# A change to a kernel

A Trainium2 kernel in raw Bass for eight cores. Each change is traced through the code before it is run; then its result is given, and at the end why.

## The inputs

From the reference program:

~~~python
kernel_name = 'mk_prb_d1_jaxref_2048_3ae323'
def setup_inputs(seed: int = 0):
    np.random.seed(seed)
    _w = jnp.asarray
    def _L0_attn_setup():
        import jax, jax.numpy as jnp
        import numpy as np
        import math
        HIDDEN = 2048
        NUM_HEADS = 16
        HEAD_SIZE = HIDDEN // NUM_HEADS
        BATCH = 2
        SEQ = 2048
        key = jax.random.key(seed)
        k_x, k_wq, k_bq, k_wo, k_bo = jax.random.split(key, 5)
        scale_in = 1.0 / math.sqrt(HIDDEN)
        return {'x': jax.random.normal(k_x, (BATCH, SEQ, HIDDEN), dtype=jnp.float32), 'Wqkv': jax.random.normal(k_wq, (HIDDEN, 3 * HIDDEN), dtype=jnp.float32) * scale_in, 'bqkv': jax.random.normal(k_bq, (3 * HIDDEN,), dtype=jnp.float32) * 0.01, 'Wo': jax.random.normal(k_wo, (HIDDEN, HIDDEN), dtype=jnp.float32) * scale_in, 'bo': jax.random.normal(k_bo, (HIDDEN,), dtype=jnp.float32) * 0.01}
    _L0_attn_in = _L0_attn_setup()
    def _L0_ffn_setup():
        import jax, jax.numpy as jnp
        import numpy as np
        QMAX = 127.0
        EPS = 1e-08
        def _quant_dequant(v, axis):
            scale = jnp.max(jnp.abs(v), axis=axis, keepdims=True) / QMAX
            scale = jnp.maximum(scale, EPS)
            q = jnp.clip(jnp.round(v / scale), -QMAX, QMAX)
            return q * scale
        def _ste(v, axis):
            return v + jax.lax.stop_gradient(_quant_dequant(v, axis) - v)
        key = jax.random.key(seed)
        k1, k2, k3 = jax.random.split(key, 3)
        H, I = (2048, 5632)
        x = jax.random.normal(k1, (4, 2048, H), dtype=jnp.float32)
        w_gate_up = jax.random.normal(k2, (2 * I, H), dtype=jnp.float32) * H ** (-0.5)
        w_down = jax.random.normal(k3, (H, I), dtype=jnp.float32) * I ** (-0.5)
        return {'x': x, 'w_gate_up': w_gate_up, 'w_down': w_down}
    _L0_ffn_in = _L0_ffn_setup()
    _d = {
        "L0_attn_x": _L0_attn_in["x"],
        "L0_attn_Wqkv": _L0_attn_in["Wqkv"],
        "L0_attn_bqkv": _L0_attn_in["bqkv"],
        "L0_attn_Wo": _L0_attn_in["Wo"],
        "L0_attn_bo": _L0_attn_in["bo"],
        "L0_ffn_w_gate_up": _L0_ffn_in["w_gate_up"],
        "L0_ffn_w_down": _L0_ffn_in["w_down"],
    }
    _x0 = _d["L0_attn_x"]
    _d["L0_attn_x"] = jax.random.normal(jax.random.fold_in(jax.random.key(seed), 1), (4, 4096, 2048), dtype=_x0.dtype)
    del _x0
    return _d
~~~

## The kernel

This version passes the check below. Parts that the changes do not touch are left out, as marked.

~~~python
import contextlib
import numpy as np
import ml_dtypes
import concourse.bass as bass
import concourse.mybir as mybir
from concourse.bass_utils import run_bass_kernel_spmd
F32 = mybir.dt.float32
F16 = mybir.dt.float16
BF16 = mybir.dt.bfloat16
AF = mybir.ActivationFunctionType
ALU = mybir.AluOpType
AX = mybir.AxisListType
B, S, D = 4, 4096, 2048
NH, HD = 16, 128
DFF = 5632
NCORE = 8
QSC = 1.0 / float(np.sqrt(128.0))
INV127 = float(np.float32(1.0 / 127.0))
EPS_LN = 1e-5
EPS_Q = 1e-8
NT = S // 128
OS = S // 2
ONT = OS // 128
NIC = DFF // 128
# ... lines 25 to 29 left out
RING = 6
NLEAD = RING * 8
NKQ = 16 * 8 + 16 * 4
NUNIT = NKQ + 4 * 32
NJOB = 16 + NR1
def proj_unit(u):
    if u < NLEAD:
        return u % RING, u // RING
    if u < 128:
        return RING + (u - NLEAD) // 8, (u - NLEAD) % 8
    if u < NKQ:
        return 16 + (u - 128) // 4, (u - 128) % 4
    return 32 + 4 * ((u - NKQ) // 32), (u - NKQ) % 32
def item_first(i):
    if i < RING:
        return i
    if i < 16:
        return NLEAD + 8 * (i - RING)
    if i < 32:
        return 128 + 4 * (i - 16)
    return NKQ + 32 * ((i - 32) // 4)
def item_end(i):
    if i < RING:
        return NLEAD - RING + i + 1
    if i < 16:
        return NLEAD + 8 * (i - RING + 1)
    if i < 32:
        return 128 + 4 * (i - 16 + 1)
    return NKQ + 32 * ((i - 32) // 4 + 1)
def proj_order():
    order = []
    u = 0
    for t in range(NT + 1):
        if t < NT:
            order.append(("ln", t))
        order += [("item", k) for k in {3: (0,), 4: (1, 2), 5: (3,), 6: (4, 5)}.get(t, ())]
        if t >= 1:
            order.append(("tr", t - 1))
            if t - 1 >= 3:
                n = (2, 1, 2, 1)[t % 4] if t < NT else NLEAD - u
                order += [("unit", u + i) for i in range(n)]
                u += n
    placed = RING
    turn = -1
    for u in range(NLEAD, NUNIT):
        while placed < 48 and u >= min(item_end(placed - RING) + 1, item_first(placed)):
            order.append(("item", placed))
            placed += 1
        order.append(("unit", u))
        while turn < NJOB and u >= NLEAD and (turn + 2) * (NUNIT - NLEAD) <= (u - NLEAD + 1) * (NJOB + 1):
            order.append(("turn", turn))
            turn += 1
    while turn < NJOB:
        order.append(("turn", turn))
        turn += 1
    return order
def stage_proj(nc, sem, T):
    const_ld = sem("const_ld")
    const_done = sem("const_done")
    x_ld = [sem(f"sa_xld{i}") for i in range(3)]
    bn_step = sem("sa_bn")
    stat_done = sem("sa_stat")
    sd_done = sem("sa_sd")
    rstd_done = sem("sa_rstd")
    coef_done = sem("sa_coef")
    norm_done = sem("sa_norm")
    tr_done = sem("sa_tr")
    tra_done = sem("sa_tra")
    trv_done = sem("sa_trv")
    w_ld = [sem(f"sa_wld{i}") for i in range(3)]
    w_cast = sem("sa_cast")
# ... lines 101 to 111 left out
    sx_st = sem("sa_sxst")
    order = proj_order()
    with contextlib.ExitStack() as es:
        def sb(name, shape, dt, **kw):
            return es.enter_context(nc.sbuf_tensor(name, shape, dt, **kw))
        xnT = sb("sa_xnT", [128, 16 * S], BF16)
        wst = [sb(f"sa_wst{i}", [128, 1024], F32) for i in range(3)]
        wqb = sb("sa_wqb", [128, RING * 2048], BF16)
        kq = [sb(f"sa_kq{i}", [128, 512], BF16) for i in range(4)]
        bvb = [sb(f"sa_bvb{i}", [128, 512], F32) for i in range(2)]
# ... lines 122 to 126 left out
        bn6 = sb("sa_bn6", [128, 2 * 24], F32)
        mv = sb("sa_mv", [128, 2 * NT], F32)
        sdv = sb("sa_sdv", [128, NT], F32)
        rstd = sb("sa_rstd_sb", [128, NT], F32)
        nmr = sb("sa_nmr", [128, NT], F32)
        am = sb("sa_am_sb", [128, NJOB], F32)
        rc = sb("sa_rc_sb", [128, NJOB], F32)
        ps = [es.enter_context(nc.psum_tensor(f"sa_ps{i}", [128, 512], F32))[:] for i in range(4)]
        pt2 = [es.enter_context(nc.psum_tensor(f"sa_pt{i}", [128, 1024], F32)) for i in range(2)]
# ... lines 136 to 138 left out
        def bank(u):
            return ps[u % 4] if u < NLEAD else ps[u % 8]
        def scale_of(j):
            return T.sx_all[:, j:j + 1] if j < 16 else T.s1_all[:, j - 16:j - 15]
        with nc.Block() as block:
            @block.sync
            def _(sync):
                for t in range(NT):
                    if t >= 3:
                        sync.wait_ge(norm_done, t - 2)
                    sync.dma_start(out=x3[t % 3], in_=T.x_in[t * 128:(t + 1) * 128, :]
                                   ).then_inc(x_ld[t % 3], 16)
                for j in range(NJOB):
                    if j < 2:
                        sync.wait_ge(norm_done, NT - 1 + j)
                    else:
                        sync.wait_ge(y_done, j - 1)
# ... lines 156 to 159 left out
            def _(gpsimd):
                def load_half(h):
                    gpsimd.dma_start(out=wst[h % 3][:],
                                     in_=T.wqkv[h // 2, :, (h % 2) * 1024:(h % 2 + 1) * 1024]
                                     ).then_inc(w_ld[h % 3], 16)
                for h in range(3):
                    load_half(h)
                for what, k in order:
                    if what == "item":
                        for h in (2 * k, 2 * k + 1):
                            if h + 3 < 96:
                                gpsimd.wait_ge(w_cast, h + 1)
                                load_half(h + 3)
                    elif what == "unit":
                        item, blk = proj_unit(k)
                        if k < NKQ:
                            gpsimd.wait_ge(kq_done, k + 1)
                            dst = T.kT_st if item < 16 else T.qT_st
                            n = item % 16
                            dst = dst[n * 128:(n + 1) * 128, blk * 512:(blk + 1) * 512]
                        else:
                            v = (item - 32) // 4
                            gpsimd.wait_ge(v_done, k - NKQ + 1)
                            dst = T.v_r[blk, :, 4 * v:4 * v + 4, :]
# ... lines 184 to 188 left out
                        gpsimd.dma_start(out=dst, in_=kq[k % 4][:]).then_inc(out_st[k % 4], 16)
                        if k in (NLEAD, NLEAD + 1):
                            v = k - NLEAD
                            gpsimd.dma_start(out=bvb[v][:],
                                             in_=bass.AP(T.bv_t, v * 512, [[0, 128], [1, 512]])
                                             ).then_inc(bv_ld[v], 16)
                    elif what == "turn" and k >= 0 and k < NJOB:
                        gpsimd.wait_ge(q_done, k + 1)
                        dst = (T.qx_st[k * 128:(k + 1) * 128, :] if k < 16
# ... lines 198 to 209 left out
            def _(tensor):
                tensor.wait_ge(const_ld, 16 * 3)
                for what, k in order:
                    if what == "tr":
                        tensor.wait_ge(norm_done, k + 1)
                        if k >= 2:
# ... lines 216 to 220 left out
                        mm.then_inc(tr_done, 1)
                    if what != "unit":
                        continue
                    u = k
                    item, blk = proj_unit(u)
                    first = u == item_first(item)
                    if not first:
                        tensor.wait_ge(w_cast, 2 * (item + (1 if u < NKQ else 4)))
                    if u < NLEAD and item == 0:
                        tensor.wait_ge(tra_done, 4 * (blk + 1))
                        tensor.wait_ge(trv_done, 4 * (blk + 1))
                    if 4 <= u < NLEAD + 4:
                        tensor.wait_ge(kq_done, u - 3)
                    elif u >= NLEAD + 8:
                        if u - 8 < NKQ:
                            tensor.wait_ge(kq_done, u - 7)
                        else:
                            tensor.wait_ge(v_done, u - 7 - NKQ)
                    for dc in range(16):
                        if first and u < NKQ and dc % 8 == 0:
                            tensor.wait_ge(w_cast, 2 * item + dc // 8 + 1)
                        if first and u >= NKQ and dc % 2 == 0:
                            tensor.wait_ge(w_cast, 2 * item + dc // 2 + 1)
                        if u < NKQ:
                            at = (item % RING) * 2048 + dc * 128
                            mm = tensor.matmul(bank(u), wqb[:, at:at + 128],
                                               xnT[:, dc * S + blk * 512: dc * S + (blk + 1) * 512],
                                               start=(dc == 0), stop=(dc == 15))
                        else:
                            at = ((item + dc // 4) % RING) * 2048 + (dc % 4) * 512
                            mm = tensor.matmul(bank(u),
                                               xnT[:, dc * S + blk * 128: dc * S + (blk + 1) * 128],
                                               wqb[:, at:at + 512],
                                               start=(dc == 0), stop=(dc == 15))
                    mm.then_inc(mm_done, 1)
            @block.scalar
            def _(scalar):
                scalar.dma_start(out=T.bq_sb[:], in_=T.bqkv2).then_inc(const_ld, 16)
                scalar.dma_start(out=T.ident[:], in_=T.ident_in).then_inc(const_ld, 16)
                scalar.dma_start(out=T.mk_sb[:], in_=T.masks_in).then_inc(const_ld, 16)
                scalar.wait_ge(const_done, 5)
                for what, k in order:
                    if what == "ln":
                        scalar.wait_ge(stat_done, k + 1)
                        scalar.activation(out=sdv[:, k:k + 1], in_=mv[:, 2 * k + 1:2 * k + 2],
                                          func=AF.Sqrt, bias=T.eps_c[:]).then_inc(sd_done, 1)
                        scalar.wait_ge(coef_done, k + 1)
                        if k >= 2:
                            scalar.wait_ge(tr_done, k - 1)
                        scalar.activation(out=xnb[k % 2][:], in_=x3[k % 3], func=AF.Identity,
                                          scale=rstd[:, k:k + 1], bias=nmr[:, k:k + 1]
                                          ).then_inc(norm_done, 1)
                    elif what == "tr":
                        scalar.wait_ge(tr_done, k + 1)
                        scalar.activation(out=xnT_r[:, 0:8, k * 128:(k + 1) * 128],
                                          in_=ptr[k % 2][:, 0:8, :], func=AF.Identity
                                          ).then_inc(tra_done, 1)
                    elif what == "unit" and k < NKQ:
                        item, blk = proj_unit(k)
                        col = 16 + item if item < 16 else item - 16
                        scalar.wait_ge(mm_done, k + 1)
                        if k >= 4:
                            scalar.wait_ge(out_st[k % 4], 16 * (k // 4))
                        scalar.activation(out=kq[k % 4][:], in_=bank(k), func=AF.Identity,
                                          scale=1.0 if item < 16 else QSC,
                                          bias=T.bqs_sb[:, col:col + 1]).then_inc(kq_done, 1)
                    elif what == "turn":
                        if 0 <= k < NJOB:
                            scalar.wait_ge(rc_done, k + 1)
                            if k >= 2:
                                scalar.wait_ge(q_done, k - 1)
                            scalar.activation(out=y16[k % 2], in_=xt[k % 2][:],
                                              func=AF.Identity, scale=rc[:, k:k + 1],
                                              bias=T.m16_c[:]).then_inc(y_done, 1)
                        if k + 1 < 16:
                            t = k + 1
                            scalar.wait_ge(x_ld[t % 2], 16 * (11 + t // 2 + 1))
                            scalar.activation(out=xt[t % 2][:], in_=xt[t % 2][:],
                                              func=AF.Identity, scale=rstd[:, t:t + 1],
                                              bias=nmr[:, t:t + 1]).then_inc(n_done, 1)
            @block.vector
            def _(vector):
                vector.memset(T.ones_f[:], 1.0).then_inc(const_done, 1)
                vector.memset(T.eps_c[:], EPS_LN).then_inc(const_done, 1)
                vector.memset(T.m16_c[:], MAGIC16).then_inc(const_done, 1)
                vector.wait_ge(const_ld, 16 * 3)
                vector.tensor_scalar(out=T.bqs_sb[:, 0:16], in0=T.bq_sb[:, 0:16], scalar1=QSC,
                                     scalar2=None, op0=ALU.mult).then_inc(const_done, 1)
                vector.tensor_copy(out=T.bqs_sb[:, 16:32], in_=T.bq_sb[:, 16:32]
                                   ).then_inc(const_done, 1)
                for what, k in order:
                    if what == "ln":
                        vector.wait_ge(x_ld[k % 3], 16 * (k // 3 + 1))
                        s6 = (k % 2) * 24
                        for c in range(4):
                            vector.bn_stats(out=bn6[:, s6 + 6 * c:s6 + 6 * c + 6],
                                            in_=x3[k % 3][:, c * 512:(c + 1) * 512]
                                            ).then_inc(bn_step, 1)
                        vector.wait_ge(bn_step, 4 * (k + 1))
                        vector.bn_aggr(out=mv[:, 2 * k:2 * k + 2], in_=bn6[:, s6:s6 + 24]
                                       ).then_inc(stat_done, 1)
                        vector.wait_ge(sd_done, k + 1)
                        vector.reciprocal(out=rstd[:, k:k + 1], in_=sdv[:, k:k + 1]
                                          ).then_inc(rstd_done, 1)
                        vector.wait_ge(rstd_done, k + 1)
                        vector.scalar_tensor_tensor(out=nmr[:, k:k + 1], in0=mv[:, 2 * k:2 * k + 1],
                                                    scalar=-1.0, in1=rstd[:, k:k + 1],
                                                    op0=ALU.mult, op1=ALU.mult
                                                    ).then_inc(coef_done, 1)
                    elif what == "tr":
                        vector.wait_ge(tr_done, k + 1)
                        vector.tensor_copy(out=xnT_r[:, 8:16, k * 128:(k + 1) * 128],
                                           in_=ptr[k % 2][:, 8:16, :]).then_inc(trv_done, 1)
                    elif what == "item":
                        if k >= RING:
                            vector.wait_ge(mm_done, item_end(k - RING))
                        for h in (2 * k, 2 * k + 1):
                            at = (k % RING) * 2048 + (h % 2) * 1024
                            vector.wait_ge(w_ld[h % 3], 16 * (h // 3 + 1))
                            vector.tensor_copy(out=wqb[:, at:at + 1024], in_=wst[h % 3][:]
                                               ).then_inc(w_cast, 1)
                    elif what == "unit" and k >= NKQ:
                        item, blk = proj_unit(k)
                        v = (item - 32) // 4
                        vector.wait_ge(bv_ld[v % 2], 16 * (v // 2 + 1))
                        vector.wait_ge(mm_done, k + 1)
                        vector.wait_ge(out_st[k % 4], 16 * (k // 4))
                        vector.tensor_add(out=kq[k % 4][:], in0=bank(k), in1=bvb[v % 2][:]
                                          ).then_inc(v_done, 1)
                    elif what == "turn":
                        j = k + 1
                        if j < NJOB:
# ... lines 353 to 365 left out
                        if 0 <= k < NJOB:
# ... lines 367 to 369 left out
                            else:
                                vector.wait_ge(tr_done, NT - 1 + k)
                            vector.tensor_scalar(out=xnb[k % 2][:], in0=y16[k % 2],
                                                 scalar1=-MAGIC16, scalar2=None, op0=ALU.add
                                                 ).then_inc(q_done, 1)
def pair_list():
    out = []
    for u in range(4 * NH):
        qb = u % 4
        out += [(u, 4 * qb + r, 128 * r) for r in range(4)]
        out += [(u, i, 0) for i in range(4 * qb)]
    return out
LEAD = 8
NU = 4 * NIC
NSTEP = LEAD + 4 * NU + 8
W2H = DFF // 2
W2C = W2H // 4
ROWP = 38
QLAG = 14
QW = 11 * 512
DB = [0, 1, 2, 3, 3, 2, 1, 0]
BUF = [0, 1, 0, 1, 1, 0, 1, 0]
NLOAD = [1, 1, 2, 2, 2, 2, 3, 3]
def w2_tick(s):
    t = s - LEAD
    return (t // ROWP, t % ROWP) if 0 <= t < 16 * ROWP else None
def stage_mix(nc, sem, T):
    qx_ld = [sem(f"sb_qxld{i}") for i in range(4)]
    head_ld = [sem("sb_ld0"), sem("sb_ld1")]
    s_done = sem("sb_s")
    exp_done = sem("sb_exp")
    mask_done = sem("sb_mask")
    sum_done = sem("sb_sum")
    pre_done = sem("sb_pre")
    pv_done = sem("sb_pv")
    otf_done = sem("sb_otf")
    den_done = sem("sb_den")
    row_done = sem("sb_row")
    d4_ld = sem("sb_d4ld")
    rcp_done = sem("sb_rcp")
    rc_st = sem("sb_rcst")
    rbs_ld = sem("sb_rbsld")
    ob_done = sem("sb_ob")
    ot_st = [sem("sb_st0"), sem("sb_st1")]
    sx_ld = sem("sc_sxld")
    half_done = sem("sc_half")
    w_ld = [[sem(f"sc_w{n}ld{i}") for i in range(2)] for n in "gu"]
    g_mm = sem("sc_gmm")
    u_mm = sem("sc_umm")
    gd_done = sem("sc_gd")
    th_done = sem("sc_th")
    m_done = sem("sc_m")
    h_done = sem("sc_h")
    ha_done = sem("sc_ha")
    run_done = sem("sc_run")
    h_st = [sem("sc_st0"), sem("sc_st1")]
    w2_ld = sem("sq_ld")
    am_step = sem("sq_am")
    rc_done = sem("sq_rc")
    y_done = sem("sq_y")
    q_done = sem("sq_q")
    qt_done = sem("sq_qt")
    wq_st = sem("sq_st")
    sc_st = sem("sq_scst")
    wo_ld = [sem("sc_wold0"), sem("sc_wold1")]
    wo_cast = sem("sc_wocast")
    bo_ld = sem("sd_bold")
    ot_ld = [sem("sd_otld0"), sem("sd_otld1")]
    wo_mm = sem("sd_mm")
# ... lines 439 to 463 left out
    NP = len(pairs)
    NUA = 4 * NH
    mask_count = [0]
    for u, i, _ in pairs:
        mask_count.append(mask_count[-1] + (1 if i >= 4 * (u % 4) else 0))
    unit_end = [g + 1 for g in range(NP) if g + 1 == NP or pairs[g + 1][0] != pairs[g][0]]
    ends = {g - 1: u for u, g in enumerate(unit_end)}
    def ended(s, late):
        return ends.get(s - late)
    def half_at(s):
        t = s - LEAD
        return (t // 4, (t // 2) % 2, t % 2) if 0 <= t < 4 * NU else None
    def unit_after(s, late):
        t = s - LEAD - late
        return t // 4 if t % 4 == 0 and 0 <= t < 4 * NU else None
    with contextlib.ExitStack() as es:
        def sb(name, shape, dt, **kw):
            return es.enter_context(nc.sbuf_tensor(name, shape, dt, **kw))
        def pp(name, cols):
            return es.enter_context(nc.psum_tensor(name, [128, cols], F32))
# ... lines 484 to 486 left out
        def f32(at, cols):
            return aux[:, at:at + cols]
        def b16(at, cols):
            return aux[:, at:at + cols // 2].bitcast(BF16)
# ... lines 491 to 494 left out
        KT = [wob[:, 4096 * i:4096 * (i + 1)] for i in range(2)]
        VN = [wob[:, 8192 + 4096 * i:8192 + 4096 * (i + 1)] for i in range(2)]
        QT = [wob[:, 16384 + OS * i:16384 + OS * (i + 1)] for i in range(2)]
# ... lines 498 to 530 left out
        d4 = sb("sb_d4", [128, 2 * 4], F32)
        r4 = sb("sb_r4", [128, 2 * 4], F32)
        am8 = sb("sq_am8", [128, 8], F32)
        am = sb("sq_am_sb", [128, 16], F32)
# ... lines 535 to 554 left out
        def pt_r(g, a, b):
            return pt[g % 4].rearrange("p (a c) -> p a c", a=2)[:, :, a:b]
        with nc.Block() as block:
            @block.sync
            def _(sync):
                def load_head(n):
                    bi = n % 2
                    sync.dma_start(out=QT[bi], in_=T.qT_st[n * 128:(n + 1) * 128, :]
                                   ).then_inc(head_ld[bi], 16)
                    sync.dma_start(out=KT[bi], in_=T.kT_st[n * 128:(n + 1) * 128, :]
                                   ).then_inc(head_ld[bi], 16)
                    sync.dma_start(out=VN[bi], in_=T.v_st[n]).then_inc(head_ld[bi], 16)
                def load_qx(b):
                    sync.dma_start(out=qxT_r[:, :, b * 512:(b + 1) * 512],
                                   in_=T.qx_st[b * 512:(b + 1) * 512, :],
                                   transpose=True).then_inc(qx_ld[b], 16)
                def load_w1(c, up):
                    w, r = (w1u, NIC + c) if up else (w1g, c)
                    sync.dma_start(out=w[c % 2].rearrange("p (h i) -> p h i", h=16),
                                   in_=T.w1q_st[r * 128:(r + 1) * 128, :],
                                   transpose=True).then_inc(w_ld[up][c % 2], 16)
                def load_otc(tt):
                    sync.dma_start(out=otc[tt % 2].rearrange("p (c q) -> p c q", c=16),
                                   in_=otT_r[:, :, tt * 128:(tt + 1) * 128]
                                   ).then_inc(ot_ld[tt % 2], 16)
                load_head(0)
                load_w1(0, 0)
                load_qx(0)
                load_w1(0, 1)
                sync.dma_start(out=sxb, in_=bass.AP(T.sxd_t, 0, [[0, 128], [1, OS]])
                               ).then_inc(sx_ld, 16)
                for b in range(1, 4):
                    load_qx(b)
                load_head(1)
                load_w1(1, 0)
                load_w1(1, 1)
                for s in range(NSTEP):
                    u = ended(s, 3)
                    if u is not None and u % 4 == 3 and u // 4 + 2 < NH:
                        sync.wait_ge(pv_done, unit_end[u])
                        load_head(u // 4 + 2)
                    u = unit_after(s, 4)
                    if u is not None and u % 4 == 3 and u // 4 + 2 < NIC:
                        sync.wait_ge(u_mm, u + 1)
                        load_w1(u // 4 + 2, 0)
                        load_w1(u // 4 + 2, 1)
                    tick = w2_tick(s)
                    if tick is not None and tick[1] in (23, 33):
                        n = 2 * tick[0] + (1 if tick[1] == 33 else 0)
                        sync.wait_ge(q_done, 4 * (n + 1))
                        if n >= 1:
                            sync.wait_ge(wq_st, 16 * n)
                        sync.dma_start(out=qnT.rearrange("p (i d) -> p i d", d=128), in_=qn,
                                       transpose=True).then_inc(qt_done, 16)
                    if s == NP + 18:
                        for i in range(2):
                            sync.wait_ge(ot_st[i], 16 * NUA // 2)
                        load_otc(0)
                        load_otc(1)
                    if s == NP + 4:
                        sync.wait_ge(y_done, 8 * 16)
                        sync.wait_ge(den_done, NUA)
                        sync.dma_start(out=wt[:, 0:D], in_=T.wo_in[0:128, :]
                                       ).then_inc(wo_ld[0], 16)
                        sync.dma_start(out=acc, in_=T.wo_in[128:256, :]
                                       ).then_inc(wo_ld[1], 16)
                    if s >= NP + 8 and (s - NP - 8) % 4 == 0:
                        k = (s - NP - 8) // 4 + 2
                        if k < 16:
                            sync.wait_ge(wo_cast, k - 1)
                            sync.dma_start(out=wt[:, 0:D] if k % 2 == 0 else acc,
                                           in_=T.wo_in[k * 128:(k + 1) * 128, :]
                                           ).then_inc(wo_ld[k % 2], 16)
                def load_h(ic):
                    sync.dma_start(out=hld[ic % 2], in_=T.hT_st[ic * 128:(ic + 1) * 128, 0:1024]
                                   ).then_inc(h_ld[ic % 2], 16)
                def load_w2q(v, q):
                    j = 4 * DB[v]
                    sync.dma_start(out=quarter[BUF[v]][q].rearrange("p (k x) -> p k x", k=4),
                                   in_=T.w2T_r[:, j:j + 4, q * 1408:(q + 1) * 1408]
                                   ).then_inc(w2q_ld[BUF[v]][q], 16)
                def load_s2(v):
                    sync.dma_start(out=sb2[BUF[v]],
                                   in_=bass.AP(T.s2d_t, DB[v] * 512, [[0, 128], [1, 512]])
                                   ).then_inc(s2_ld[BUF[v]], 16)
# ... lines 640 to 683 left out
            def _(tensor):
                for s in range(NSTEP):
# ... lines 686 to 707 left out
                    g = s - 2
                    if 0 <= g < NP:
                        u, i, c0 = pairs[g]
                        bi, n = (u // 4) % 2, 512 - c0
# ... lines 712 to 723 left out
                        mm.then_inc(pv_done, 1)
                    if s < NP:
                        u, i, c0 = pairs[s]
                        bi, n = (u // 4) % 2, 512 - c0
# ... lines 728 to 737 left out
                        mm.then_inc(s_done, 1)
                    u = ended(s, 3)
                    if u is not None:
                        tensor.wait_ge(pre_done, u + 1)
# ... lines 742 to 745 left out
                for u in range(4 * ONT):
# ... lines 747 to 757 left out
                    if u < 2:
                        tensor.wait_ge(gd_done, NU - 1 + u)
                    elif u < 4:
                        tensor.wait_ge(m_done, NU - 3 + u)
                    else:
# ... lines 763 to 768 left out
                def down(v, tt, q):
                    w2 = quarter[BUF[v]][q].rearrange("p (k i d) -> p k i d", k=4, i=11)
                    for i in range(11):
                        at = (tt * NIC + 11 * q + i) * 128
                        mm = tensor.matmul(pd[tt], qhT[:, at:at + 128], w2[:, :, i, :],
                                           start=(q == 0 and i == 0), stop=(q == 3 and i == 10))
                    return mm
# ... lines 776 to 796 left out
            def _(scalar):
                for s in range(NSTEP):
                    if s < NP:
                        u, i, c0 = pairs[s]
                        n = 512 - c0
# ... lines 802 to 805 left out
                        scalar.activation(out=pt_r(s, 0, n), in_=ssp_r[:, :, 0:n], func=AF.Exp
                                          ).then_inc(exp_done, 1)
                    u = ended(s, 2)
                    if u is not None:
                        scalar.wait_ge(pv_done, unit_end[u])
                        if u >= 3:
                            scalar.wait_ge(ob_done, u - 2)
                        scalar.activation(out=otf[u % 3], in_=pot[:], func=AF.Identity
                                          ).then_inc(otf_done, 1)
                    u = ended(s, 4)
                    if u is not None:
                        scalar.wait_ge(den_done, u + 1)
# ... lines 818 to 852 left out
                def load_h2(ic):
                    scalar.dma_start(out=hl2[ic % 2],
                                     in_=T.hT_st[ic * 128:(ic + 1) * 128, 1024:2048]
                                     ).then_inc(h2_ld[ic % 2], 16)
# ... lines 857 to 870 left out
            def _(vector):
# ... lines 872 to 875 left out
                for s in range(NSTEP):
                    g = s - 1
                    if 0 <= g < NP:
                        u, i, c0 = pairs[g]
                        n = 512 - c0
# ... lines 881 to 912 left out
                    u = unit_after(s, 4)
                    if u is not None:
                        c = u // 4
                        vector.wait_ge(u_mm, u + 1)
                        vector.wait_ge(gd_done, u + 1)
                        if u >= 1:
                            vector.wait_ge(h_done, u)
                        vector.scalar_tensor_tensor(
                            out=m, in0=pu[u % 2][:], scalar=T.s1_all[:, NIC + c:NIC + c + 1],
                            in1=gd[u % 2], op0=ALU.mult, op1=ALU.mult).then_inc(m_done, 1)
                    u = unit_after(s, 5)
                    if u is not None:
                        c, tb = u // 4, u % 4
                        vector.wait_ge(th_done, u + 1)
                        vector.wait_ge(m_done, u + 1)
                        if tb == 0 and c >= 2:
                            vector.wait_ge(h_st[c % 2], 16 * (c // 2))
                            vector.wait_ge(ha_done, 4 * (c - 1))
                        vector.scalar_tensor_tensor(
                            out=hb[c % 2][:, tb * 512:(tb + 1) * 512], in0=th, scalar=1.0,
                            in1=m, op0=ALU.add, op1=ALU.mult).then_inc(h_done, 1)
                    u = unit_after(s, 7)
                    if u is not None:
                        cs = slice((u % 4) * 512, (u % 4 + 1) * 512)
                        vector.wait_ge(ha_done, u + 1)
                        vector.wait_ge(run_done, max(1, u - 2))
                        vector.tensor_max(out=run[:, cs], in0=ha, in1=run[:, cs]
                                          ).then_inc(run_done, 1)
                    u = ended(s, 8)
                    if u is not None:
                        b4 = (u % 2) * 4
                        vector.wait_ge(d4_ld, 16 * (u + 1))
                        if u >= 2:
                            vector.wait_ge(rc_st, 16 * (u - 1))
                        vector.reciprocal(out=r4[:, b4:b4 + 4], in_=d4[:, b4:b4 + 4]
                                          ).then_inc(rcp_done, 1)
                    u = ended(s, 14)
                    if u is not None:
                        vector.wait_ge(rbs_ld, 16 * (u + 1))
                        vector.wait_ge(otf_done, u + 1)
                        if u >= 2:
                            vector.wait_ge(ot_st[u % 2], 16 * (u // 2))
                        vector.tensor_mul(out=otb[u % 2], in0=otf[u % 3], in1=rbs
                                          ).then_inc(ob_done, 1)
                    tick = w2_tick(s)
                    if tick is not None:
                        j, p = tick
                        k = p - 4 if 4 <= p < 8 else p - 8 if 12 <= p < 16 else None
                        if k is not None:
                            if p == 4:
                                vector.wait_ge(w2_ld, 16 * (3 * j + 1))
                            if p == 12:
                                vector.wait_ge(w2_ld, 16 * (3 * j + 2))
                            vector.reduce_max(out=am8[:, k:k + 1],
                                              in_=wt[:, (k % 4) * W2C:(k % 4 + 1) * W2C],
                                              axis=AX.X, apply_absolute_value=True
                                              ).then_inc(am_step, 1)
                        if p == 16:
                            vector.wait_ge(am_step, 10 * j + 8)
                            vector.reduce_max(out=am[:, j:j + 1], in_=am8[:], axis=AX.X
                                              ).then_inc(am_step, 1)
                            vector.wait_ge(am_step, 10 * j + 9)
                            vector.tensor_scalar(out=sc[:, j:j + 1], in0=am[:, j:j + 1],
                                                 scalar1=INV127, scalar2=EPS_Q, op0=ALU.mult,
                                                 op1=ALU.max).then_inc(am_step, 1)
# ... lines 978 to 981 left out
                        if k is not None:
# ... lines 983 to 986 left out
                            vector.tensor_scalar(out=qn[:, (k % 4) * W2C:(k % 4 + 1) * W2C],
                                                 in0=y16[k % 2], scalar1=-MAGIC16,
                                                 scalar2=None, op0=ALU.add).then_inc(q_done, 1)
                    if s >= NP + 8 and (s - NP - 8) % 4 == 0:
                        k = (s - NP - 8) // 4
                        if k < 16:
                            if k == 0:
                                vector.wait_ge(pv_done, NP)
                                vector.wait_ge(sum_done, NP)
                            if k == 12:
                                vector.wait_ge(wq_st, 16 * 32)
# ... lines 998 to 1089 left out
                        vector.wait_ge(out_st[i], 16 * (u // 2))
                    vector.scalar_tensor_tensor(out=fd[i], in0=pd[tt],
                                                scalar=T.sh_all[:, tok:tok + 1], in1=sb2[BUF[v]],
                                                op0=ALU.mult, op1=ALU.mult).then_inc(fd_done, 1)
                    vector.wait_ge(fd_done, u + 1)
                    vector.wait_ge(t1_done, u + 1)
                    vector.tensor_add(out=fd[i], in0=ab[i], in1=fd[i]).then_inc(ob_fin, 1)
            @block.gpsimd
            def _(gpsimd):
                def load_w2(j, half):
                    gpsimd.dma_start(out=wt, in_=T.w2_in[j * 128:(j + 1) * 128,
                                                            half * W2H:(half + 1) * W2H]
                                     ).then_inc(w2_ld, 16)
                for s in range(NSTEP):
                    u = unit_after(s, 6)
                    if u is not None:
                        c, tb = u // 4, u % 4
                        if tb == 3:
                            gpsimd.wait_ge(h_done, u + 1)
                            gpsimd.dma_start(out=T.hT_st[c * 128:(c + 1) * 128, :],
                                             in_=hb[c % 2]).then_inc(h_st[c % 2], 16)
                    u = ended(s, 4)
                    if u is not None:
                        b4 = (u % 2) * 4
                        gpsimd.wait_ge(row_done, u + 1)
                        if u >= 2:
                            gpsimd.wait_ge(rcp_done, u - 1)
                        gpsimd.dma_start(out=d4[:, b4:b4 + 4], in_=dnr).then_inc(d4_ld, 16)
                    u = ended(s, 8)
                    if u is not None:
                        b4 = (u % 2) * 4
                        gpsimd.wait_ge(rcp_done, u + 1)
                        gpsimd.dma_start(out=bass.AP(T.dnd_t, u * 512, [[4, 128], [1, 4]]),
                                         in_=r4[:, b4:b4 + 4]).then_inc(rc_st, 16)
                    u = ended(s, 10)
                    if u is not None:
                        gpsimd.wait_ge(rc_st, 16 * (u + 1))
                        if u >= 1:
                            gpsimd.wait_ge(ob_done, u)
                        gpsimd.dma_start(out=rbs,
                                         in_=bass.AP(T.dnd_t, u * 512, [[0, 128], [1, 512]])
                                         ).then_inc(rbs_ld, 16)
                    u = ended(s, 15)
                    if u is not None:
                        n, qb = u // 4, u % 4
                        gpsimd.wait_ge(ob_done, u + 1)
                        gpsimd.dma_start(out=T.otT[n * 128:(n + 1) * 128,
                                                   qb * 512:(qb + 1) * 512],
                                         in_=otb[u % 2]).then_inc(ot_st[u % 2], 16)
                    tick = w2_tick(s)
                    if tick is not None:
                        j, p = tick
                        if p == 0 and j == 0:
                            load_w2(0, 0)
                        if p == 8:
                            gpsimd.wait_ge(am_step, 10 * j + 4)
                            load_w2(j, 1)
                        if p == 17:
                            gpsimd.wait_ge(rc_done, j + 1)
                            gpsimd.dma_start(out=bass.AP(T.s2d_t, j * 128, [[1, 128]]),
                                             in_=sc[:, j:j + 1]).then_inc(sc_st, 16)
                        if p == 21:
                            gpsimd.wait_ge(y_done, 8 * j + 4)
                            load_w2(j, 0)
                        if p in (25, 35):
                            half = 1 if p == 25 else 0
                            gpsimd.wait_ge(qt_done, 16 * (2 * j + 2 - half))
                            gpsimd.dma_start(out=T.w2T_st[j, :, half * W2H:(half + 1) * W2H],
                                             in_=qnT).then_inc(wq_st, 16)
                        if p == 31 and j < 15:
                            gpsimd.wait_ge(y_done, 8 * j + 8)
# ... lines 1161 to 1172 left out
                def load_xa(u):
                    v, tt = u // 8, u % 8
                    rs = slice(((v // 4) * 8 + tt) * 128, ((v // 4) * 8 + tt + 1) * 128)
                    cs = slice(DB[v] * 512, (DB[v] + 1) * 512)
                    gpsimd.dma_start(out=xa, in_=T.x_in[rs, cs]).then_inc(xa_ld, 16)
                    gpsimd.dma_start(out=ab[u % 2], in_=T.abuf[rs, cs]).then_inc(ab_ld[u % 2], 16)
# ... lines 1179 to 1204 left out
def build_nc():
    nc = bass.Bass("TRN2", target_bir_lowering=False)
    T = Shared()
    def given(name, shape, dt=F32):
        return nc.dram_tensor(name, shape, dt, kind="ExternalInput")
    def kept(name, shape, dt=BF16):
        return nc.dram_tensor(name, shape, dt, kind="Internal")
# ... lines 1212 to 1221 left out
    T.out = nc.dram_tensor("out", [OS, D], F32, kind="ExternalOutput").ap()
    T.qx_st = kept("qx_st", [OS, D]).ap()
    T.qT_st = kept("qT_st", [D, OS]).ap()
    T.kT_st = kept("kT_st", [D, S]).ap()
    v4 = kept("v_st", [NH, 128, NT, HD]).ap()
    T.v_st = v4.rearrange("n p t h -> n p (t h)")
    T.v_r = v4.rearrange("n p t h -> t p n h")
# ... lines 1229 to 1241 left out
    with contextlib.ExitStack() as top:
        def sem(name):
            return top.enter_context(nc.semaphore(name))
        def sb(name, shape, dt, **kw):
            return top.enter_context(nc.sbuf_tensor(name, shape, dt, **kw))
# ... lines 1247 to 1259 left out
def _masks_np(half):
    m = np.zeros((128, 256), dtype=np.float32)
    i = np.arange(128)[:, None]
    j = np.arange(128)[None, :]
    m[:, 0:128] = (i <= j).astype(np.float32)
    m[:, 128:256] = float(half)
    return m.astype(ml_dtypes.bfloat16)
def _own_rows(half):
    return np.concatenate([np.arange(128 * (2 * k + half), 128 * (2 * k + half) + 128)
                           for k in range(16)])
def _items(wqkv):
    w = wqkv.reshape(16, 128, 3, 2048)
    k = w[:, :, 1].reshape(16, 128, 16, 128).transpose(2, 1, 0, 3)
    q = w[:, :, 0].reshape(16, 128, 16, 128).transpose(2, 1, 0, 3)
    v = w[:, :, 2].reshape(4, 4, 128, 4, 512).transpose(3, 0, 2, 1, 4)
    return np.ascontiguousarray(np.concatenate(
        [k.reshape(16, 128, 2048), q.reshape(16, 128, 2048), v.reshape(16, 128, 2048)]))
def kernel(L0_attn_x, L0_attn_Wqkv, L0_attn_bqkv, L0_attn_Wo, L0_attn_bo,
# ... lines 1278 to 1294 left out
    for c in range(NCORE):
        b, h = c // 2, c % 2
        xp = np.ascontiguousarray(
            np.concatenate([x[b][rows[h]], x[b][rows[1 - h]]], axis=0))
        in_maps.append(dict(
            x=xp, wqkv=items, bqkv2=bqkv2, bv=bv, wo=wo,
            bo=bo1, w1=w1, w2=w2, masks=masks[h], ident=ident))
# ... lines 1302 to 1308 left out
~~~

## The check

Each version is built for the chip and then run in the instruction-level simulator with its race detector on. The run must end, and the outputs must be finite and agree with the reference within bounds. A version can fail by a data race, a semaphore race, a deadlock, NaN or inf, wrong values, a read of memory that it has not written, or a refusal by the build. The simulator fills memory that was never written with NaN and refuses most reads of bytes that still belong to an earlier tile.

## Change 1, to the kernel above

~~~diff
--- before.py
+++ after.py
@@ -59,16 +59,21 @@
 def proj_order():
     order = []
     u = 0
-    for t in range(NT + 1):
+    for t in range(NT + 2):
+        if 0 <= t - 1 < NT:
+            order.append(("norm", t - 1))
         if t < NT:
-            order.append(("ln", t))
-        order += [("item", k) for k in {3: (0,), 4: (1, 2), 5: (3,), 6: (4, 5)}.get(t, ())]
-        if t >= 1:
-            order.append(("tr", t - 1))
-            if t - 1 >= 3:
-                n = (2, 1, 2, 1)[t % 4] if t < NT else NLEAD - u
+            order.append(("stat", t))
+        if 3 <= t < 3 + RING:
+            order.append(("item", t - 3))
+        if t >= 2:
+            order.append(("tr", t - 2))
+            if t - 2 >= 3:
+                n = (2, 1, 2, 1)[(t - 1) % 4] if t - 2 < NT - 1 else NLEAD - u
                 order += [("unit", u + i) for i in range(n)]
                 u += n
+        if t < NT:
+            order.append(("sqrt", t))
     placed = RING
     turn = -1
     for u in range(NLEAD, NUNIT):
@@ -260,10 +265,11 @@
                 scalar.dma_start(out=T.mk_sb[:], in_=T.masks_in).then_inc(const_ld, 16)
                 scalar.wait_ge(const_done, 5)
                 for what, k in order:
-                    if what == "ln":
+                    if what == "sqrt":
                         scalar.wait_ge(stat_done, k + 1)
                         scalar.activation(out=sdv[:, k:k + 1], in_=mv[:, 2 * k + 1:2 * k + 2],
                                           func=AF.Sqrt, bias=T.eps_c[:]).then_inc(sd_done, 1)
+                    elif what == "norm":
                         scalar.wait_ge(coef_done, k + 1)
                         if k >= 2:
                             scalar.wait_ge(tr_done, k - 1)
@@ -309,7 +315,7 @@
                 vector.tensor_copy(out=T.bqs_sb[:, 16:32], in_=T.bq_sb[:, 16:32]
                                    ).then_inc(const_done, 1)
                 for what, k in order:
-                    if what == "ln":
+                    if what == "stat":
                         vector.wait_ge(x_ld[k % 3], 16 * (k // 3 + 1))
                         s6 = (k % 2) * 24
                         for c in range(4):
@@ -319,6 +325,7 @@
                         vector.wait_ge(bn_step, 4 * (k + 1))
                         vector.bn_aggr(out=mv[:, 2 * k:2 * k + 2], in_=bn6[:, s6:s6 + 24]
                                        ).then_inc(stat_done, 1)
+                    elif what == "norm":
                         vector.wait_ge(sd_done, k + 1)
                         vector.reciprocal(out=rstd[:, k:k + 1], in_=sdv[:, k:k + 1]
                                           ).then_inc(rstd_done, 1)
@@ -606,7 +613,7 @@
                             sync.wait_ge(wq_st, 16 * n)
                         sync.dma_start(out=qnT.rearrange("p (i d) -> p i d", d=128), in_=qn,
                                        transpose=True).then_inc(qt_done, 16)
-                    if s == NP + 18:
+                    if s == NP + 26:
                         for i in range(2):
                             sync.wait_ge(ot_st[i], 16 * NUA // 2)
                         load_otc(0)
@@ -938,7 +945,7 @@
                         vector.wait_ge(run_done, max(1, u - 2))
                         vector.tensor_max(out=run[:, cs], in0=ha, in1=run[:, cs]
                                           ).then_inc(run_done, 1)
-                    u = ended(s, 8)
+                    u = ended(s, 9)
                     if u is not None:
                         b4 = (u % 2) * 4
                         vector.wait_ge(d4_ld, 16 * (u + 1))
@@ -946,7 +953,7 @@
                             vector.wait_ge(rc_st, 16 * (u - 1))
                         vector.reciprocal(out=r4[:, b4:b4 + 4], in_=d4[:, b4:b4 + 4]
                                           ).then_inc(rcp_done, 1)
-                    u = ended(s, 14)
+                    u = ended(s, 21)
                     if u is not None:
                         vector.wait_ge(rbs_ld, 16 * (u + 1))
                         vector.wait_ge(otf_done, u + 1)
@@ -1115,13 +1122,13 @@
                         if u >= 2:
                             gpsimd.wait_ge(rcp_done, u - 1)
                         gpsimd.dma_start(out=d4[:, b4:b4 + 4], in_=dnr).then_inc(d4_ld, 16)
-                    u = ended(s, 8)
+                    u = ended(s, 9)
                     if u is not None:
                         b4 = (u % 2) * 4
                         gpsimd.wait_ge(rcp_done, u + 1)
                         gpsimd.dma_start(out=bass.AP(T.dnd_t, u * 512, [[4, 128], [1, 4]]),
                                          in_=r4[:, b4:b4 + 4]).then_inc(rc_st, 16)
-                    u = ended(s, 10)
+                    u = ended(s, 13)
                     if u is not None:
                         gpsimd.wait_ge(rc_st, 16 * (u + 1))
                         if u >= 1:
@@ -1129,7 +1136,7 @@
                         gpsimd.dma_start(out=rbs,
                                          in_=bass.AP(T.dnd_t, u * 512, [[0, 128], [1, 512]])
                                          ).then_inc(rbs_ld, 16)
-                    u = ended(s, 15)
+                    u = ended(s, 22)
                     if u is not None:
                         n, qb = u // 4, u % 4
                         gpsimd.wait_ge(ob_done, u + 1)
~~~

### Trace

1. Hunks in diff order.
 - `proj_order`: "ln" becomes "stat", "sqrt" and "norm". Trip t emits norm t-1, stat t, item t-3, tr t-2, its units, then sqrt t. The loop has 34 trips.
 - Scalar "ln" splits into "sqrt" (`sdv`, `sd_done`) and "norm" (`xnb`, `norm_done`).
 - Vector "ln" splits into "stat" (`bn6`, `mv`, `stat_done`) and "norm" (`rstd`, `nmr`, `coef_done`).
 - Sync: the `load_otc` step moves from NP+18 to NP+26 (`ot_st`, `ot_ld`).
 - Vector: the reciprocal moves from lateness 8 to 9 (`r4`, `rcp_done`), and the multiply from 14 to 21 (`otb`, `ob_done`).
 - Gpsimd: the `rc_st` store moves from 8 to 9, the `rbs` load from 10 to 13, and the `otT` store from 15 to 22.

2. Does the new order starve an engine? Every engine walks the same list. stat t and sqrt t sit in trip t, norm t in trip t+1, and tr t in trip t+2. Scalar norm k waits `tr_done` k-1, meaning tr k-2, which is in trip k. The x load t waits `norm_done` t-2, meaning norm t-3 in trip t-2, before stat t. Every dependency points backwards in the list, so there is no cycle.

3. Unit counts. At t=5, `(t - 1) % 4` is 0, so n=2 gives units 0 and 1. t=6 gives unit 2, t=7 gives 3 and 4, t=8 gives 5, and t=9 (tr 7) gives 6 and 7. Unit 6 is item 0, block 1, and needs tr 0 to 7. Through tr 30 there are 28 trips and 42 units. At t=33 the remaining 48-42=6 follow tr 31. Items 0 to 5 arrive at t=3 to 8, so units 3 and 4 at t=7 find items 3 and 4 placed, and unit 5 at t=8 finds item 5.

4. Is `bn6` reused too soon? stat k overwrites the slot that `bn_aggr` k-2 read. Just before it, vector norm k-1 waits `sd_done` k, and sqrt k-1 had waited `stat_done` k, so that read is finished. `mv` for norm is covered by the same chain. `rstd` is covered by `rstd_done`, and `nmr` by `coef_done`. The Trainium skill says program order alone does not make a same-engine read-after-write safe on VectorE; here each such read has a semaphore. `x3` is read by scalar norm after `coef_done`, which follows the vector's `x_ld` wait.

5. Stage mix bounds. Pairs per head are 4+8+12+16=40, so NP=640, and NSTEP=8+704+8=720. The last unit ends at 639. Its multiply is at step 660, its store at 661, and `load_otc` at 666, so all are reached and sync waits after the store's step. Some `wo` loads (k=5 and 6) now precede the `ot_st` wait. They go to `acc` and `wt`, which loads k=0 to 4 already use. Their casts land in `wob` columns 10240 to 14335, the VN part, ordered by `pv_done`. The remaining aliases are on left-out lines.

6. `otf` has three slots. Scalar unit u writes at E_u+2 after `ob_done` u-2. The smallest E_u - E_{u-3} is 4+8+12=24, so that is step E_{u-3}+26, against the multiply at +21. No stall cycle arises.

7. `rbs` has one buffer. Gpsimd loads unit u at E_u+13 after `ob_done` u, the multiply at E_{u-1}+21. For u=4 (length 4) gpsimd stands at E_3+17 while the vector must reach E_3+21. Could the vector need gpsimd meanwhile? With E_3=39 and E_4=43, gpsimd stalls at 56 and the vector multiplies at 60. The reciprocal of unit 5 at 51+9=60 comes first and needs `d4` of unit 5, loaded at 55, which is before 56. A `w2` load at p=8 on step 56 would be needed at p=12 on step 60, but the multiply precedes the tick block within that step. The gap closes, narrowly.

8. Now `rc_st`, one semaphore for all units. Does the wait before the `rbs` load count only its own store? Ends are E_0=3, E_1=11, E_2=23, E_3=39, E_4=43. In the old code the store of 3 was at 47, the load of 3 with `wait_ge(rc_st, 64)` at 49, and the store of 4 at 51. The wait came between the stores, so only four stores could be counted.

9. In the new code the store of 3 is at 48, the store of 4 at 43+9=52, and the load of 3 at 39+13=52. In step 52 `ended(s, 9)` stands before `ended(s, 13)`. Gpsimd therefore issues store 4, with `.then_inc(rc_st, 16)`, and only then executes `gpsimd.wait_ge(rc_st, 16 * (u + 1))`, which is 64.

10. Does something else confirm store 3 before store 4? Store 4 waits `rcp_done` 5. The vector's reciprocal 4 waits `rc_st` 16*(4-1)=48, which covers stores 0 to 2 only. Its `d4_ld` 80 concerns loads. The earlier `rbs` load 2 was at 36, with a wait of 48. Nothing waits for 64 before store 4 is issued. Stores 3 and 4 can be in flight together, and 64 can be reached by part of store 3 plus part of store 4.

11. Is the shared gpsimd queue an order? The Trainium skill says two DMAs through one engine are not ordered in completion, and that two in flight on one semaphore let a wait pass before the first has landed. The consequence is that `rbs` for unit 3 can read `dnd` row 3 before it is written. The fault repeats at every head boundary, u=3, 7, ..., 59.

12. Remaining semaphores. `rbs_ld`: each load waits `ob_done` u, and that multiply waited the previous `rbs_ld`. `ot_st` has two semaphores: store u follows multiply u, which waited `ot_st[u%2]` for store u-2. Neither overlaps.

13. Weighing. The projection rewrite holds, and the step-7 stall does not close a cycle. The fault is in `rc_st`: from unit 3 on, increments of two unordered stores can meet one wait. The overlap follows from program order, so an ordering check should find it on any schedule. A data race on `dnd` is its consequence and ranks second. The forecast is a semaphore race.

Verdict before the run: it fails with a semaphore race (chance of passing: 10 in 100).

### Result

The version failed with a semaphore race.

~~~text
SemaphoreRace: Pool (I-38133) waits for semaphore $152 sb_rcst >= 64, which can be met by Pool (I-38130) (incremented it to 64) and also by Pool (I-38132) (incremented it to 80): on hardware the wait may pass after either.
~~~

## Trying a fix

Steps 9 and 10 found this fault: in step 52, I-38130 is unit 3's store (to 64), I-38132 unit 4's (to 80), and I-38133 is the wait before load 3. The load block must precede the store block in that step.

~~~diff
--- before.py
+++ after.py
@@ -1123,10 +1123,4 @@
                             gpsimd.wait_ge(rcp_done, u - 1)
                         gpsimd.dma_start(out=d4[:, b4:b4 + 4], in_=dnr).then_inc(d4_ld, 16)
-                    u = ended(s, 9)
-                    if u is not None:
-                        b4 = (u % 2) * 4
-                        gpsimd.wait_ge(rcp_done, u + 1)
-                        gpsimd.dma_start(out=bass.AP(T.dnd_t, u * 512, [[4, 128], [1, 4]]),
-                                         in_=r4[:, b4:b4 + 4]).then_inc(rc_st, 16)
                     u = ended(s, 13)
                     if u is not None:
@@ -1137,4 +1131,10 @@
                                          in_=bass.AP(T.dnd_t, u * 512, [[0, 128], [1, 512]])
                                          ).then_inc(rbs_ld, 16)
+                    u = ended(s, 9)
+                    if u is not None:
+                        b4 = (u % 2) * 4
+                        gpsimd.wait_ge(rcp_done, u + 1)
+                        gpsimd.dma_start(out=bass.AP(T.dnd_t, u * 512, [[4, 128], [1, 4]]),
+                                         in_=r4[:, b4:b4 + 4]).then_inc(rc_st, 16)
                     u = ended(s, 22)
                     if u is not None:
~~~

Load u now waits for 16 * (u + 1) before store u+1 at every boundary, since unit ends lie at least 4 apart. The vector's waits on rc_st are safe too: later stores follow the counted increments. The swap adds no cycle: load 3 needs store 3 and multiply 2, both earlier. The stall at step 56 is unchanged. The main risk is an aliasing fault on left-out lines near the end of the stage. Chance of passing: 84 in 100.

The patched version passed the check.

The pass bears out the forecast: the swap cures the fault, with all new lateness offsets kept. Of the three instructions named above, unit 3's store is issued in step 48; only store 4 and the wait are in step 52. The patched version was not run on a chip. What it gives up is the overlap of store 4 with load 3's waits in step 52. "The load block must precede the store block" is too strong: `ended(s, 12)` for the load would put its wait at step 51, also before store 4 (not run).

## Why change 1 failed

The deciding rule is in the message and in the Trainium skill's DMA page: two DMAs in flight on one semaphore can fill the count before the first has landed. An increment that a wait does not count is safe when it is ordered after that wait, or after the increments that the wait counted. Before the change, the lateness offsets 8 and 10 gave the first order at every unit boundary: the smallest gap between unit ends is 4, so the next store came at 12 or later. A chip could load stale `dnd` values in the failing version (not run on a chip).

The trace in hindsight. The forecast before the first run was right, and steps 8 to 10 decided it. Step 7 has one false premise, "p=8 on step 56": with `t = s - LEAD` and `ROWP = 38`, step 56 is p=10, and p=8 falls on step 54, before the stall, with its p=12 wait on step 58. At the later head boundaries the stall begins at p=12, 14, ..., 36, and the last one lies past the ticks, so the case does not arise and the conclusion stands. Step 2's "Every engine walks the same list" is loose, since sync runs its own loops, but its x loads are treated there. Step 5's cast columns and its remaining aliases rest on left-out lines. The pass of the patched version, which keeps the new projection order and the multiply at lateness 21, settles steps 2 to 4 and the stall of step 7 for the checker. The race on `dnd` that the trace ranked second was not reported; it would be a consequence of the same wait.

To carry over. When lateness offsets of a store and of the wait on its semaphore change, recompute both for the shortest unit gap and check whether the next store's increment can be issued before that wait; where both fall on one step of one engine, the order of the blocks decides that. A store issued before the wait is still safe if something else orders its increment after the increments that the wait counts.
